# A change to a kernel

A Trainium2 kernel in raw Bass. Each change is traced through the code before it is run; then its result is given, and at the end why.

## The inputs

The reference program's inputs, by name, type and shape:

~~~text
L0_attn_x: float32 [1, 1024, 256]
L0_attn_Wq: float32 [16, 256, 16]
L0_attn_bq: float32 [16, 16]
L0_attn_Wk: float32 [16, 256, 16]
L0_attn_bk: float32 [16, 16]
L0_attn_Wv: float32 [16, 256, 16]
L0_attn_bv: float32 [16, 16]
L0_attn_Wo: float32 [256, 256]
L0_attn_bo: float32 [256]
L0_ffn_router_w: float32 [32, 256]
L0_ffn_router_b: float32 [32]
L0_ffn_gate_w: float32 [32, 192, 256]
L0_ffn_up_w: float32 [32, 192, 256]
L0_ffn_down_w: float32 [32, 256, 192]
L0_ffn_shared_gate_w: float32 [192, 256]
L0_ffn_shared_up_w: float32 [192, 256]
L0_ffn_shared_down_w: float32 [256, 192]
L1_attn_wq: float32 [256, 256]
L1_attn_wk: float32 [256, 256]
L1_attn_wv: float32 [256, 256]
L1_attn_wo: float32 [256, 256]
L1_ffn_w_norm: float32 [256]
L1_ffn_w_router: float32 [256, 32]
L1_ffn_w_gate: float32 [32, 256, 176]
L1_ffn_w_up: float32 [32, 256, 176]
L1_ffn_w_down: float32 [32, 176, 256]
L1_ffn_sw_gate: float32 [256, 704]
L1_ffn_sw_up: float32 [256, 704]
L1_ffn_sw_down: float32 [704, 256]
L1_ffn_w_shared_gate: float32 [256, 1]
~~~

## The kernel

This version passes the check below. Parts that the changes do not touch are left out, as marked.

~~~python
import numpy as np
import concourse.bass as bass
from concourse import mybir
from contextlib import ExitStack
F32 = mybir.dt.float32
BF16 = mybir.dt.bfloat16
I32 = mybir.dt.int32
U32 = mybir.dt.uint32
ALU = mybir.AluOpType
ACT = mybir.ActivationFunctionType
AX = mybir.AxisListType
P = 128
T = 1024
NT = T // P
D = 256
KD = D // P
H = 16
DH = D // H
HG = 4
NG = H // HG
CH = 512
NC = T // CH
TPC = CH // P
E = 32
K = 4
# ... lines 26 to 32 left out
Q_PARTS = (0, 0, 0, 1, 1, 1, 2)
K_PARTS = (0, 1, 2, 0, 1, 2, 0)
# ... lines 35 to 38 left out
KQ = NPROD * DH
NSH = 2
KX = KQ + NSH
# ... lines 42 to 44 left out
HALF = P // 2
FULL = 1
SFULL = tuple(w // P for w in SHARED)
UPC = 2 * FULL + 1
# ... lines 49 to 55 stand in the diff
ROW_RING = 8
OUT_RING = 4
LAG = RING - 1
ROWS_EARLY = ROW_RING + 2 * LAG - 1
W_FIRST = 4
SPARE = 16
QUARTERS = 4
# ... lines 63 to 75 stand in the diff
        out += [(1, b), (1, TPC + b)]
    return out
# ... lines 78 to 91 left out
RB = 3
# ... lines 93 to 142 left out
NORMS = (("attention0a", TPC), ("attention0b", TPC), ("output0", NT), ("experts0", TPC), ("sum0", NT),
         ("attention1", TPC), ("output1", NT), ("experts1", NT), ("sum1", NT))
SCALED = {name: n + 1 for n, (name, _) in enumerate(NORMS)}
NORMED = {name: sum(t for _, t in NORMS[:n]) for n, (name, _) in enumerate(NORMS)}
DVE_PARTS = ((0, 0), (0, 1))
POOL_PARTS = ((1, 0), (1, 1))
# ... lines 149 to 158 left out
    def step(self, ins):
        self.n += 1
        ins.then_inc(self.sem, 1)
    def wait(self, back=0):
        self.eng.wait_ge(self.sem, self.n - back)
    def link(self, ins):
        self.step(ins)
        self.wait()
def build(nc, a, out):
    ctx = ExitStack()
    with ctx:
        sems = {}
        def S(name):
            if name not in sems:
                sems[name] = ctx.enter_context(nc.semaphore(name))
            return sems[name]
# ... lines 175 to 181 left out
        def take_part(eng, L, m, j, part):
            eng.wait_ge(S(f"parts_p{part}_{L}"), 2 * m + j + 1)
            q = qkf(m, j)
            eng.tensor_tensor(q if part == 1 else by_rows(part_of(m, j, 2)), q, by_rows(part_of(m, j, part - 1)),
                              ALU.subtract)\
# ... lines 187 to 193 stand in the diff
        xT = sb("xT", [P, KD, T])
        hb = sb("hb", [P, NT, D])
        identf = sb("identf", [P, P])
        identb = sb("identb", [P, P], BF16)
        mask_q = sb("mask_q", [P, P], BF16)
        before = sb("before", [P, P], BF16)
        ones = sb("ones", [P, P], BF16)
# ... lines 201 to 215 left out
        V = sb("V", [P, NT, H, 32])
# ... lines 217 to 221 left out
        QA = sb("QA", [P, H, T], BF16)
        KA = sb("KA", [P, H, T], BF16)
        X = sb("X", [P, 10240])
# ... lines 225 to 239 left out
        swapped_late = hb[:, :, :].rearrange("p (j c) n -> p j (c n)", j=2)
        cos_late = X[:, PB * 2048:PB * 2048 + T]
        rden = sb("rden", [P, 2, TPC, HG])
# ... lines 243 to 252 stand in the diff
        shout = X[:, 4096:6144].rearrange("p (t n) -> p t n", t=NT)
        Vall = V[:, :, :, :].rearrange("p a b c -> p (a b c)")
        sums = [t.rearrange("p (t n) -> p t n", t=NT) for t in
                (X[:, 6144:8192], X[:, 8192:10240], Vall[:, 0:2048], Vall[:, 2048:4096])]
        onehot = X[:, 8192:9216].rearrange("p (t k e) -> p t k e", t=NT, k=K)
        prod = X[:, 9216:10240].rearrange("p (t k e) -> p t k e", t=NT, k=K)
# ... lines 259 to 276 stand in the diff
        filler = X[:, 7232:7232 + TILES[0]]
        token_rows_i = X[:, 7424:7424 + TILES[0]].bitcast(I32)
# ... lines 279 to 288 stand in the diff
        tixf = sb("tixf", [P, NT, K])
# ... lines 290 to 292 left out
        gsum = sb("gsum", [P, NT])
# ... lines 294 to 309 stand in the diff
        block = ctx.enter_context(nc.Block())
        @block.sync
        def _(sp):
# ... lines 313 to 321 left out
            def row_of(dst, name, sem):
                n = dst.shape[1]
                sp.dma_start(dst[:, :], a[name].rearrange("(o n) -> o n", o=1).broadcast_to([P, n])).then_inc(sem, 16)
# ... lines 325 to 340 left out
            for L in range(2):
# ... lines 342 to 382 left out
                def expert_in(g, e):
                    sp.dma_start(w_ex[:, g % ROW_RING, :], a[f"ex{L}"][bass.ds(e, 1)].rearrange("o p n -> (o p) n"))\
                      .then_inc(S(f"w_{g % ROW_RING}"), 16)
                def rest_in(g, e):
                    at = HALF * (g % 2)
                    sp.dma_start(w_rest[at:at + HALF, g % ROW_RING // 2, :],
                                 a[f"dn{L}"][bass.ds(e, 1)].rearrange("o p n -> (o p) n"))\
                      .then_inc(S(f"w_{g % ROW_RING}"), 16)
                def expert_of(i):
                    return i if L == 1 else sp.value_load(texp_i[0:1, i:i + 1], min_val=0, max_val=E - 1)
                def rows_out():
                    by_token = token_rows[L].rearrange("(t p) n -> p t n", p=P)
                    if L == 0:
                        sp.wait_ge(S("normed"), NORMED["experts0"] + TPC)
# ... lines 397 to 409 stand in the diff
                    if i >= ROW_RING:
                        sp.wait_ge(S("e_down"), g - ROW_RING + 1)
# ... lines 412 to 416 left out
                    elif i >= ROW_RING:
                        sp.wait_ge(S("e_down"), g - ROW_RING + 2)
                    rest_in(g, e)
                even = None
                for i in range(NTILE[L]):
                    if L == 0 and i == W_FIRST:
                        sp.wait_ge(S(f"rows_{W_FIRST - 1}"), 16)
# ... lines 424 to 426 left out
                for x in range(OUT_RING):
                    g = E0[L] + NTILE[L] - 1 - x
                    sp.wait_ge(S(f"written_{g % OUT_RING}"), 16 * uses(g, OUT_RING))
# ... lines 430 to 439 left out
        @block.gpsimd
# ... lines 441 to 447 stand in the diff
            for t in (identf, identb, mask_q):
                ch.step(pool.memset(t[:, :], 0.0))
            for t in (before, ones, ones_row):
                ch.step(pool.memset(t[:, :], 1.0))
            ch.step(pool.memset(upto[:, :, :], 1.0))
            ch.step(pool.iota(iota_e[:, :], pattern=[[1, E]], base=0, channel_multiplier=0,
                              allow_small_or_imprecise_dtypes=True))
# ... lines 455 to 462 stand in the diff
            ch.step(pool.memset(row_limit[0:SPARE, :], 0.0))
            ch.step(pool.iota(spare_row[0:SPARE, :], pattern=[[SPARE, TILES[0]]], base=0, channel_multiplier=1,
                              allow_small_or_imprecise_dtypes=True))
            for t in (identf, identb):
                ch.step(pool.affine_select(out=t[:, :], in_=t[:, :], compare_op=ALU.not_equal, fill=1.0,
                                           base=0, pattern=[[-1, P]], channel_multiplier=1))
            ch.step(pool.affine_select(out=mask_q[:, :], in_=mask_q[:, :], compare_op=ALU.is_ge, fill=-BIG,
                                       base=0, pattern=[[-1, P]], channel_multiplier=1))
# ... lines 471 to 475 left out
            ch.wait()
            pool.memset(empty[:, 0:1], 0.0).then_inc(S("consts"), 1)
            pool.wait_ge(S("consts"), 1)
            for L in range(2):
# ... lines 480 to 497 left out
                for st in range(NG * NSTEP):
# ... lines 499 to 506 left out
                    pool.affine_select(out=block_p, in_=block_p, compare_op=ALU.is_ge, fill=0.0, base=0,
# ... lines 508 to 523 stand in the diff
                        bounds_check=T - 1, oob_is_err=False).then_inc(S(f"rows_{g % ROW_RING}"), 16)
                def rows_to_outs(i):
                    g = E0[L] + i
                    pool.wait_ge(S("e_sb"), g + 1)
                    pool.indirect_dma_start(
                        out=outs[L], out_offset=bass.IndirectOffsetOnAxis(ap=token[L][:, i:i + 1], axis=0),
                        in_=erows[:, g % OUT_RING, :], in_offset=None,
# ... lines 531 to 544 stand in the diff
            pe.wait_ge(S("consts"), 1)
            def turn_out(tag, n):
                return S("xT_act" if n == 0 else "xT_dve"), turned(tag) + KD
            def transposes(tag, src, ready):
                for n in range(NC):
                    pe.wait_ge(*ready[n])
                    for k in range(KD):
# ... lines 552 to 554 left out
                        mm.then_inc(S("turned"), 1)
            for L in range(2):
# ... lines 557 to 696 left out
                def shared_up(u, those=(0, 1)):
# ... lines 698 to 706 left out
                    if those[-1] == 1 or j == SFULL[L]:
                        mm.then_inc(S("s_gu"), 1)
# ... lines 709 to 714 left out
                if L == 0:
                    for j in range(NT):
                        mm = pe.matmul(ps[0:E, 5, 0:1], picked[:, j, :], ones[:, 0:1], start=(j == 0), stop=(j == NT - 1))
                    mm.then_inc(S("counts"), 1)
                for i in range(NT):
                    for j in range(i + 1):
                        mm = pe.matmul(ps[:, 4, i * E:(i + 1) * E], (ones if j < i else before)[:, :],
# ... lines 722 to 742 stand in the diff
                                               parts[:, i, k, :, :].rearrange("p a n -> p (a n)"),
                                               start=(i == 0 and k == 0), stop=(i == NT - 1 and k == K - 1))
# ... lines 745 to 754 stand in the diff
                        pe.wait_ge(S("sh_sb"), NT * L + i - 1)
                    for j in range(nsc):
                        mm = pe.matmul(ps[:, shared_bank(L, i), 0:D], actv[:, j, i * P:(i + 1) * P], w_sdn[:, j, :],
                                       start=(j == 0), stop=(j == nsc - 1))
                    mm.then_inc(S("sh_down"), 1)
# ... lines 760 to 766 stand in the diff
                        pe.wait_ge(S("rowsT"), g - 1)
# ... lines 768 to 777 stand in the diff
                    for m in range(UPC):
# ... lines 779 to 785 stand in the diff
                    r = g % ROW_RING
                    pe.wait_ge(S("e_act"), 2 * g + 2)
                    if g >= 2:
                        pe.wait_ge(S("e_sb"), g - 1)
                    pe.matmul(ps[:, 6 + g % 2, 0:D], eact[:, g % RING, 0:P], w_ex[:, r, KD * UPC * P:EW],
                              start=True, stop=False)
                    mm = pe.matmul(ps[:, 6 + g % 2, 0:D], eact[:, g % RING, P:2 * P], w_rest[:, r // 2, :],
                                   start=False, stop=True)
                    mm.then_inc(S("e_down"), 1)
# ... lines 795 to 807 stand in the diff
                    shared_down(i)
        @block.scalar
        def _(act):
            for L in range(2):
                def xT_copy(tag):
                    for k in range(KD):
# ... lines 814 to 819 left out
                        ins.then_inc(S("xT_act"), 1)
# ... lines 821 to 935 left out
                act.wait_ge(S("scaled"), SCALED[f"output{L}"])
                for i in range(NT):
                    norm(i, hb[:, i, :], ps[:, 4 + i // 2, i % 2 * D:(i % 2 + 1) * D])
                act.wait_ge(S("scaled"), SCALED[f"experts{L}"])
# ... lines 940 to 943 left out
                nsc = SFULL[L] + 1
                act.wait_ge(S(f"less_top{L}"), 1 + L)
                nc.scalar.activation(gate[:, :, :], gate[:, :, :], ACT.Exp).then_inc(S(f"gate_exp{L}"), 1)
# ... lines 947 to 953 stand in the diff
                            act.wait_ge(S("in_tile"), 1)
                        for i in range(NT):
                            for k in range(K):
                                ins = nc.scalar.activation(parts[:, i, k, 0, :], (in_tile if L == 0 else onehot)[:, i, k, :],
                                                           ACT.Copy, scale=float(i * P + (k - K) * T))
                            ins.then_inc(S("token_hi"), 1)
# ... lines 960 to 967 left out
                    ins.then_inc(S("s_silu"), 1)
                def shared_out(tiles):
                    for i in tiles:
                        act.wait_ge(S("sh_down"), i + 1)
                        nc.scalar.activation(shout[:, i, :], ps[:, shared_bank(L, i), 0:D], ACT.Copy)\
                            .then_inc(S("sh_sb"), 1)
# ... lines 974 to 985 stand in the diff
                    act.wait_ge(S("e_up"), g + 1)
                    if g >= RING:
                        act.wait_ge(S("e_act"), 2 * (g - RING + 1))
                    nc.scalar.activation(esilu[:, r, 0:P], ps[:, 2 + r, 0:P], ACT.Silu).then_inc(S("e_silu"), 1)
                    nc.scalar.activation(esilu[HALF:HALF + erest, r, P:2 * P], ps[0:erest, 2 + r, 2 * P:3 * P],
# ... lines 991 to 997 stand in the diff
                if L == 0:
                    shared_out(range(TPC, NT))
                act.wait_ge(S("scaled"), SCALED[f"sum{L}"])
# ... lines 1001 to 1003 left out
        def _(dve):
# ... lines 1005 to 1056 left out
            for L in range(2):
# ... lines 1058 to 1141 left out
                for n, tiles in enumerate(halves):
# ... lines 1143 to 1156 left out
                    if n == NC - 1:
                        v.tensor_tensor(gate[:, :, :], top[:, :, 0:K], top[:, :, 0:1].broadcast_to([P, NT, K]),
                                        ALU.subtract).then_inc(S(f"less_top{L}"), 1)
                    ch.wait()
# ... lines 1161 to 1166 left out
                    with nc.allow_low_precision(reason="zeros and ones"):
                        v.tensor_reduce(picked[:, t0:t1, :], onehot[:, t0:t1].rearrange("p t k e -> p t e k"), AX.X,
# ... lines 1169 to 1175 stand in the diff
                    if j < SFULL[L]:
                        ins = v.tensor_tensor(actv[:, j, n * CH:(n + 1) * CH], ps[:, up_bank(L, u, 1), :],
                                              ssilu[:, u % 2, :], ALU.mult)
                    else:
                        up = slice(HALF, HALF + srest)
                        ins = v.tensor_tensor(actv[0:srest, j, n * CH:(n + 1) * CH], ps[up, up_bank(L, u, 0), :],
                                              ssilu[up, u % 2, :], ALU.mult)
                    ins.then_inc(S(f"s_act{L}"), 1)
# ... lines 1184 to 1193 stand in the diff
                dve.wait_ge(S(f"gate_exp{L}"), 1 + L)
                ch.link(v.tensor_reduce(gsum[:, :], gate[:, :, :] if L == 0 else gall[:, :, :], AX.X, ALU.add))
# ... lines 1196 to 1204 left out
                    shared_mult(1)
                dve.wait_ge(S(f"ranks{L}"), 1)
# ... lines 1207 to 1216 stand in the diff
                    ch.step(v.tensor_scalar(dest[:, :, :], rank, CAP - 0.5, SKIP, ALU.is_gt, ALU.mult))
                    ch.link(v.tensor_scalar(tbeg[:, :], iota_e[:, :], float(CAP), None, ALU.mult))
                    ch.link(v.tensor_tensor(dest[:, :, :], dest[:, :, :], rank, ALU.add))
                    ins = v.tensor_tensor(dest[:, :, :], dest[:, :, :],
                                          tbeg[:, :].rearrange("p (o e) -> p o e", o=1).broadcast_to([P, NT, E]), ALU.add)
                ins.then_inc(S("dest_done"), 1)
                dve.wait_ge(S("dest_done"), L + 1)
                ch.link(v.tensor_tensor(prod[:, :, :, :], onehot[:, :, :, :],
# ... lines 1225 to 1275 stand in the diff
                    for u in range(2, nsc * NC):
                        if u - 2 < QUARTERS:
# ... lines 1278 to 1282 left out
                    def gated(tiles):
                        for i in tiles:
                            dve.wait_ge(S("sh_down"), NT + i + 1)
# ... lines 1286 to 1302 stand in the diff
                    dve.wait_ge(S("e_silu"), 2 * g + 2)
                    if g >= RING:
                        dve.wait_ge(S("e_down"), g - RING + 1)
# ... lines 1306 to 1308 left out
                    at = HALF * (g % 2)
                    v.tensor_tensor(eact[at:at + erest, r, P:2 * P], ps[up, 2 + r, 2 * P:3 * P],
                                    esilu[up, r, P:2 * P], ALU.mult).then_inc(S("e_act"), 1)
# ... lines 1312 to 1330 stand in the diff
                    t0, t1 = tiles[0], tiles[-1] + 1
# ... lines 1332 to 1335 left out
                    if L == 0 and n == 1:
# ... lines 1337 to 1345 stand in the diff
                        ch.step(v.bn_stats(stats[:, i, :], shout[:, i, :]))
# ... lines 1347 to 1371 left out
        fill = [(0, 0)] * (gate.ndim - 1) + [(0, HALF - (gate.shape[-1] - n))]
        both = np.concatenate([gate[..., :n], upw[..., :n], np.pad(gate[..., n:], fill), np.pad(upw[..., n:], fill)],
                              axis=-1)
# ... lines 1375 to 1402 left out
~~~

## The check

Each version is built for the chip and then run in the instruction-level simulator with its race detector on. The run must end, and the outputs must be finite and agree with the reference within bounds. A version can fail by a data race, a semaphore race, a deadlock, NaN or inf, wrong values, a read of memory that it has not written, or a refusal by the build. The simulator fills memory that was never written with NaN and refuses most reads of bytes that still belong to an earlier tile. The race detector takes semaphore waits and drains, with what follows from them, as order. Queue order serves between TensorE's matmuls and transposes, except in the row-tile case below; on another engine it does not order a compute instruction's write after an earlier compute instruction's read, whatever the distance. It also counts as data races, when nothing orders them, two engines on one PSUM bank and 32-partition quadrant, reads included; two matmuls from different row tiles of one tiling mode into one bank and quadrant; and two Pool instructions in which different Q7 cores both read or both write the same 16 partitions, the cores being counted from each operand's start partition. A wait on an engine's compute instruction covers its earlier compute instructions. Most reads of SBUF or PSUM bytes last written under another tensor's name are refused, padding included.

## Change 1, to the kernel above

~~~diff
--- before.py
+++ after.py
@@ -49,7 +49,8 @@
 EW = KD * UPC * P + D
 SHARED_AT = (0, NC * (SFULL[0] + 1))
 TILES = (64, 32)
-NTILE = (E + (K * T - E) // P, E)
+NROWT = K * T // P
+NTILE = (NROWT + E - 1, E)
 E0 = (0, NTILE[0])
 NR = (E, E + 1)
 RING = 4
@@ -63,13 +64,14 @@
 QT = NT // QUARTERS
 def uses(g, ring):
     return g // ring + 1
+def rows_before(i):
+    return min(i, NROWT - 1) + 1
 def turn_before(i):
     return 0 if i == 0 else min(2 * i - 1, i + LAG)
 def copy_before(i):
     return min(2 * i + 1, i + LAG)
-SLOTS_AT = D
-GATES_AT = D + K
-W = D + 2 * K
+GATES_AT = D
+W = D + K
 def exp_steps():
     out = [(0, b) for b in range(TPC)]
     for b in range(TPC):
@@ -187,7 +189,7 @@
                .then_inc(left(L, m, j, part)[0], 1)
         def sb(name, shape, dt=F32):
             return ctx.enter_context(nc.sbuf_tensor(name, shape, dt))
-        token_rows = [nc.dram_tensor(f"token_rows{L}", (T, W), F32).ap() for L in range(2)]
+        token_rows = [nc.dram_tensor(f"token_rows{L}", (T, D), F32).ap() for L in range(2)]
         outs = [nc.dram_tensor(f"outs{L}", (K * T + SPARE * TILES[0], D), F32).ap() for L in range(2)]
         xres = sb("xres", [P, NT, D])
         xn = sb("xn", [P, NT, W])
@@ -243,10 +245,14 @@
         mx = sb("mx", [P, 2, NT, HG])
         nb = sb("nb", [P, NT, NSH, HG], BF16)
         mT = sb("mT", [NSH * HG, T], BF16)
-        acts = QA[:, :, :].rearrange("p h t -> p (h t)").bitcast(F32)
+        QAf = QA[:, :, :].rearrange("p h t -> p (h t)").bitcast(F32)
+        acts = (hb[:, :, :].rearrange("p t n -> p (t n)"), QAf)
         KAf = KA[:, :, :].rearrange("p h t -> p (h t)").bitcast(F32)
         erows = X[:, 0:OUT_RING * D].rearrange("p (r n) -> p r n", r=OUT_RING)
-        rowsT = X[:, 1024:2048].rearrange("p (r k n) -> p r k n", r=RING, k=KD)
+        rowsT_all = QAf.rearrange("p (k n) -> p k n", k=KD)
+        rowsT_ring = X[:, 1024:2048].rearrange("p (r k n) -> p r k n", r=RING, k=KD)
+        def rowsT(L, i):
+            return rowsT_all[:, :, i * P:(i + 1) * P] if L == 0 else rowsT_ring[:, i % RING, :, :]
         eact = X[:, 2048:3072].rearrange("p (r n) -> p r n", r=RING)
         esilu = X[:, 3072:4096].rearrange("p (r n) -> p r n", r=RING)
         ssilu = X[:, 3072:4096].rearrange("p (r n) -> p r n", r=2)
@@ -259,18 +265,14 @@
         Vf = V[:, :, :, :].rearrange("p a b c -> p (a b c)")
         w_ex = KAf[:, 0:ROW_RING * EW].rearrange("p (r n) -> p r n", r=ROW_RING)
         w_rest = X[:, 6144:6144 + ROW_RING // 2 * D].rearrange("p (r n) -> p r n", r=ROW_RING // 2)
-        rows = Vf[:, 0:ROW_RING * W].rearrange("p (r n) -> p r n", r=ROW_RING)
+        rows = Vf[:, 0:ROW_RING * D].rearrange("p (r n) -> p r n", r=ROW_RING)
         at_place = Vf[:, 0:2048].bitcast(BF16).rearrange("p (t k n) -> p t k n", t=NT, k=K)
-        def token_parts(L):
-            return Vf[:, 2048:2048 + NT * K * TILES[L]].bitcast(BF16)\
-                .rearrange("p (t k a n) -> p t k a n", t=NT, k=K, a=2)
-        in_tile = X[:, 9216:10240].bitcast(BF16).rearrange("p (t k n) -> p t k n", t=NT, k=K)
+        token_parts = Vf[:, 2048:2048 + NT * K * NROWT].bitcast(BF16).rearrange("p (t k a n) -> p t k a n", t=NT, k=K, a=2)
+        in_tile = X[:, 9216:9728].bitcast(BF16).rearrange("p (t k n) -> p t k n", t=NT, k=K)
         empty = sb("empty", [P, D])
-        own_first = sb("own_first", [P, TILES[0]])
-        mine = Vf[:, ROW_RING * W:ROW_RING * (W + K)].rearrange("p (r k) -> p r k", r=ROW_RING)
-        egate = Vf[:, ROW_RING * (W + K):ROW_RING * (W + K + 1)]
+        lane = sb("lane", [P, 1])
         token = [sb(f"token{L}", [P, TILES[L]], I32) for L in range(2)]
-        row_of_slot = [sb(f"row_of_slot{L}", [P, TILES[L]], I32) for L in range(2)]
+        row_of_slot = [sb(f"row_of_slot{L}", [P, NROWT], I32) for L in range(2)]
         row_limit = sb("row_limit", [P, 1])
         spare_row = sb("spare_row", [P, TILES[0]])
         token_less = X[:, 7168:7168 + TILES[0]]
@@ -279,10 +281,26 @@
         iota_e = sb("iota_e", [P, E])
         iota_t = sb("iota_t", [P, TILES[0]])
         iota_p = sb("iota_p", [P, P], BF16)
-        after_end = sb("after_end", [E, TILES[0]], BF16)
+        seg = X[:, 1024:1280].rearrange("p (a n) -> p a n", a=4)
+        seg_of = X[0:E, 1280:1536].rearrange("p (a n) -> p a n", a=4)
+        ones_f = X[:, 1536:1664]
+        less_T = X[0:NROWT, 1664:1792]
+        row_tile = X[:, 1792:1856]
+        row_tile_is = X[0:NROWT, 1856:1920]
+        in_seg = X[:, 1920:1984]
+        upto_c = X[0:E, 1984:2048]
+        seg_row = X[:, 7616:7680]
+        seg_at = X[0:1, 7680:7744].bitcast(I32)
+        span = X[0:E, 7744:7746]
+        span_i = X[0:E, 7746:7748].bitcast(I32)
+        span_t = X[0:E, 7748:7750]
+        seg_n = X[0:E, 7750:7751]
+        has = X[0:E, 7751:7752]
+        seg_range = X[0:E, 7752:7754]
+        tile_less = X[0:E, 7754:7755]
+        is_seg = X[0:E, 7756:7820]
         upto = sb("upto", [E, 2, E], BF16)
         upto_n = sb("upto_n", [E, 2 * E], BF16)
-        lev = sb("lev", [P, NT])
         lg = sb("lg", [P, NT, E + 1])
         top = sb("top", [P, NT, 8])
         tix = sb("tix", [P, NT, 8], U32)
@@ -294,16 +312,13 @@
         sgate = sb("sgate", [P, NT])
         exp_of_one = sb("exp_of_one", [P, 1])
         cnt = sb("cnt", [E, 1])
-        levels = sb("levels", [E, NT])
-        ntile = sb("ntile", [E, 1])
         tbeg = sb("tbeg", [P, E])
-        tend = sb("tend", [E, 1])
         dest = sb("dest", [P, NT, E])
         slot = sb("slot", [P, NT, K])
         slot_i = X[:, 7488:7488 + NT * K].bitcast(I32).rearrange("p (t k) -> p t k", t=NT)
         place_i = X[:, 7296:7296 + NT * K].bitcast(I32).rearrange("p (t k) -> p t k", t=NT)
         tile_i = X[:, 7328:7328 + NT * K].bitcast(I32).rearrange("p (t k) -> p t k", t=NT)
-        place = X[:, 7360:7360 + NT * K // 2].bitcast(BF16).rearrange("p (t k) -> p t k", t=NT)
+        place = X[:, 7360:7360 + NT * K].rearrange("p (t k) -> p t k", t=NT)
         tile_no = X[:, 7392:7392 + NT * K].rearrange("p (t k) -> p t k", t=NT)
         texp_i = X[0:1, 7552:7552 + TILES[0]].bitcast(I32)
         ps = ctx.enter_context(nc.psum_tensor("ps", [P, 8, CH], F32))
@@ -397,13 +412,11 @@
                         sp.wait_ge(S("normed_dve"), TPC)
                     else:
                         sp.wait_ge(S("xn_f1"), NT)
-                    sp.dma_start(by_token[:, :, 0:D], xn[:, :, 0:D]).then_inc(S("rows_out"), 16)
-                    sp.wait_ge(S(f"slot_no{L}"), 1)
-                    sp.dma_start(by_token[:, :, D:W], xn[:, :, D:W]).then_inc(S("rows_out"), 16)
+                    sp.dma_start(by_token, xn[:, :, 0:D]).then_inc(S("rows_out"), 16)
                 sp.wait_ge(S(f"attn_proj{L}"), NT)
                 if L == 0:
                     rows_out()
-                    sp.wait_ge(S("tile_expert"), 1)
+                    sp.wait_ge(S("segments"), 1)
                 def weights_in(i):
                     g = E0[L] + i
                     e = expert_of(i)
@@ -441,7 +454,7 @@
         def _(pool):
             ch = Chain(pool, S("pool_own"))
             ch.step(pool.memset(empty[:, :], 0.0))
-            ch.step(pool.iota(own_first[:, :], pattern=[[P, TILES[0]]], base=0, channel_multiplier=1,
+            ch.step(pool.iota(lane[:, :], pattern=[[0, 1]], base=0, channel_multiplier=1,
                               allow_small_or_imprecise_dtypes=True))
             ch.step(pool.memset(row_limit[:, :], float(T)))
             ch.step(pool.memset(spare_row[:, :], float(2 * T)))
@@ -455,8 +468,6 @@
             ch.step(pool.iota(iota_t[:, :], pattern=[[1, TILES[0]]], base=0, channel_multiplier=0,
                               allow_small_or_imprecise_dtypes=True))
             ch.step(pool.iota(iota_p[:, :], pattern=[[1, P]], base=0, channel_multiplier=0,
-                              allow_small_or_imprecise_dtypes=True))
-            ch.step(pool.iota(lev[:, :], pattern=[[P, NT]], base=0, channel_multiplier=0,
                               allow_small_or_imprecise_dtypes=True))
             ch.wait()
             pool.memset(empty[:, 0:1], 0.0).then_inc(S("empty"), 1)
@@ -508,16 +519,19 @@
                                        pattern=[[0, HG], [1, P]], channel_multiplier=-1).then_inc(S(f"masked{L}"), 1)
                 pool.wait_ge(S(f"attn_proj{L}"), NT)
                 f = SFULL[L]
-                pool.memset(acts[HALF:P, f * T:(f + 1) * T], 0.0).then_inc(S("zero_rest"), 1)
+                if L == 0:
+                    pool.memset(ones_f, 1.0).then_inc(S("zero_rest"), 1)
+                    pool.wait_ge(S("scaled"), SCALED["experts0"])
+                    pool.wait_ge(S("zero_rest"), 1)
+                pool.memset(acts[L][HALF:P, f * T:(f + 1) * T], 0.0).then_inc(S("zero_rest"), 1)
                 pool.memset(w_sdn[HALF:P, f, :], 0.0).then_inc(S("zero_rest"), 1)
                 for x in range(2):
                     no = HALF * (1 - x)
                     pool.memset(eact[no:no + HALF, x::2, P:2 * P], 0.0).then_inc(S("zero_rest"), 1)
                 def rows_in(i):
-                    g = E0[L] + i
+                    g = NROWT * L + i
                     if i >= ROW_RING:
                         pool.wait_ge(S("e_tr"), g - ROW_RING + 1)
-                        pool.wait_ge(S("e_pick"), g - ROW_RING + 1)
                     pool.indirect_dma_start(
                         out=rows[:, g % ROW_RING, :], out_offset=None, in_=token_rows[L],
                         in_offset=bass.IndirectOffsetOnAxis(ap=row_of_slot[L][:, i:i + 1], axis=0),
@@ -531,14 +545,16 @@
                         bounds_check=K * T + SPARE * TILES[0] - 1, oob_is_err=False)\
                         .then_inc(S(f"written_{g % OUT_RING}"), 16)
                 pool.wait_ge(S("tokens"), L + 1)
-                pool.wait_ge(S("rows_out"), 32 * (L + 1))
+                pool.wait_ge(S("rows_out"), 16 * (L + 1))
                 for i in range(ROWS_EARLY):
                     rows_in(i)
                 if L == 1:
                     pool.wait_ge(S("outs_zero"), 16 * K)
                 for i in range(NTILE[L]):
-                    if i + ROWS_EARLY < NTILE[L]:
+                    if i + ROWS_EARLY < NROWT:
                         rows_in(i + ROWS_EARLY)
+                    if i == 0:
+                        pool.wait_ge(S("places"), L + 1)
                     rows_to_outs(i)
         @block.tensor
         def _(pe):
@@ -722,21 +738,25 @@
                                        picked[:, j, :], start=(j == 0), stop=(j == i))
                 mm.then_inc(S(f"ranks{L}"), 1)
                 if L == 0:
-                    pe.wait_ge(S("upto_n"), 1)
-                    pe.matmul(ps[:, 5, E:2 * E], ones[0:E, :], upto_n[:, 0:E], start=True, stop=True)
-                    pe.matmul(ps[0:E, 5, 2 * E:2 * E + 1], upto_n[:, E:2 * E], ones[0:E, 0:1], start=True, stop=True)\
+                    pe.wait_ge(S("upto"), 1)
+                    pe.wait_ge(S("zero_rest"), 1)
+                    pe.matmul(ps[:, 5, E:2 * E], ones_f[0:E, :], upto_c[:, 0:E], start=True, stop=True)
+                    pe.matmul(ps[0:E, 5, 2 * E:2 * E + 1], upto_c[:, 0:E], ones_f[0:E, 0:1], start=True, stop=True)\
                       .then_inc(S("begins"), 1)
                     shared_up(0, (1,))
-                    pe.wait_ge(S("after_end"), 1)
-                    pe.matmul(ps[0:1, 5, P:P + TILES[0]], ones[0:E, 0:1], after_end[:, :], start=True, stop=True)\
-                      .then_inc(S("texp_ps"), 1)
+                    pe.wait_ge(S("upto"), 2)
+                    for x in range(2):
+                        mm = pe.matmul(ps[0:E, 5, 2 * E + 1 + x:2 * E + 2 + x], upto_n[:, E * x:E * (x + 1)], ones[0:E, 0:1],
+                                       start=True, stop=True)
+                    mm.then_inc(S("begins"), 1)
                     shared_up(1)
                 def list_tokens():
-                    wide = 2 * TILES[L]
-                    parts = token_parts(L)
+                    wide = 2 * NROWT
+                    parts = token_parts
                     for q in range(QUARTERS):
                         pe.wait_ge(S("token_hi"), NT * L + QT * (q + 1))
-                        pe.wait_ge(S("listed"), 2 * QUARTERS * L + 2 * (q + 1))
+                        pe.wait_ge(S("token_lo"), QUARTERS * L + q + 1)
+                        pe.wait_ge(S("at_place"), QUARTERS * L + q + 1)
                         for i in range(QT * q, QT * (q + 1)):
                             for k in range(K):
                                 mm = pe.matmul(ps[:, 5, 2 * P:2 * P + wide], at_place[:, i, k, :],
@@ -745,10 +765,15 @@
                     mm.then_inc(S("token_ps"), 1)
                 for u in range(2, nsc * NC):
                     shared_up(u)
+                    if L == 0 and u == 2:
+                        pe.wait_ge(S("seg_of"), 1)
+                        pe.wait_ge(S("dest_done"), 1)
+                        pe.matmul(ps[:, 4, 0:4 * TILES[0]], ones_f[0:E, :], seg_of.rearrange("p a n -> p (a n)"),
+                                  start=True, stop=True).then_inc(S("seg_ps"), 1)
                     if u == LIST_AFTER[L]:
                         list_tokens()
-                actv = acts[:, 0:nsc * T].rearrange("p (c t) -> p c t", c=nsc)
-                pe.wait_ge(S("zero_rest"), 4 * (L + 1))
+                actv = acts[L][:, 0:nsc * T].rearrange("p (c t) -> p c t", c=nsc)
+                pe.wait_ge(S("zero_rest"), 1 + 4 * (L + 1))
                 def shared_down(i):
                     pe.wait_ge(S(f"s_act{L}"), nsc * (i // TPC + 1))
                     if i >= 2:
@@ -760,7 +785,7 @@
                 for i in range(TPC):
                     shared_down(i)
                 def e_transpose(i):
-                    g = E0[L] + i
+                    g = NROWT * L + i
                     r = g % ROW_RING
                     pe.wait_ge(S(f"rows_{r}"), 16 * uses(g, ROW_RING))
                     if g >= 2:
@@ -768,10 +793,17 @@
                     for k in range(KD):
                         mm = pe.transpose(ps[:, g % 2, k * P:(k + 1) * P], rows[:, r, k * P:(k + 1) * P], identf[:, :])
                     mm.then_inc(S("e_tr"), 1)
+                def place_lists():
+                    pe.wait_ge(S("less"), 1)
+                    pe.transpose(ps[0:NROWT, 4, 0:P], token_less[:, 0:NROWT], identf[:, :]).then_inc(S("lists_ps"), 1)
+                    pe.wait_ge(S("lists_in"), 2)
+                    pe.matmul(ps[:, 4, P:P + TILES[0]], less_T, row_tile_is, start=True, stop=True).then_inc(S("lists_ps"), 1)
                 def e_up(i):
                     g = E0[L] + i
                     r = g % ROW_RING
-                    pe.wait_ge(S("rowsT"), g + 1)
+                    pe.wait_ge(S("rowsT"), NROWT * L + rows_before(i))
+                    if L == 0:
+                        at = pe.value_load(seg_at[0:1, i:i + 1], min_val=0, max_val=(NROWT - 1) * P)
                     pe.wait_ge(S(f"w_{r}"), 32 * uses(g, ROW_RING))
                     if g >= RING:
                         pe.wait_ge(S("e_act"), 2 * (g - RING + 1))
@@ -779,7 +811,8 @@
                         for k in range(KD):
                             col = (k * UPC + m) * P
                             mm = pe.matmul(ps[:, 2 + g % RING, m * P:(m + 1) * P], w_ex[:, r, col:col + P],
-                                           rowsT[:, g % RING, k, :], start=(k == 0), stop=(k == KD - 1))
+                                           rowsT_all[:, k, bass.ds(at, P)] if L == 0 else rowsT(L, i)[:, k, :],
+                                           start=(k == 0), stop=(k == KD - 1))
                     mm.then_inc(S("e_up"), 1)
                 def e_down(i):
                     g = E0[L] + i
@@ -795,13 +828,17 @@
                 pe.wait_ge(S("dest_done"), L + 1)
                 pe.wait_ge(S(f"s_act{L}"), nsc * NC)
                 pe.wait_ge(S("sh_sb"), NT * L + TPC)
+                if L == 0:
+                    pe.wait_ge(S("segments"), 1)
                 turned_to = 0
                 for i in range(NTILE[L] + LAG):
                     if i < NTILE[L]:
-                        while turned_to <= min(turn_before(i), NTILE[L] - 1):
+                        while turned_to <= min(turn_before(i), NROWT - 1):
                             e_transpose(turned_to)
                             turned_to += 1
                         e_up(i)
+                    if L == 0 and i == 1:
+                        place_lists()
                     if i >= LAG:
                         e_down(i - LAG)
                 for i in range(TPC, NT):
@@ -947,7 +984,7 @@
                 if L == 1:
                     nc.scalar.activation(gall[:, :, :], gall[:, :, :], ACT.Exp).then_inc(S(f"gate_exp{L}"), 1)
                     nc.scalar.activation(sgate[:, :], lg[:, :, E], ACT.Tanh, scale=0.5).then_inc(S("sgate"), 1)
-                parts = token_parts(L)
+                parts = token_parts
                 for u in range(nsc * NC):
                     if u == 2:
                         if L == 0:
@@ -974,12 +1011,12 @@
                 if L == 0:
                     shared_out(range(TPC))
                 def e_tile(i):
-                    g = E0[L] + i
+                    g = NROWT * L + i
                     act.wait_ge(S("e_tr"), g + 1)
-                    if g >= RING:
-                        act.wait_ge(S("e_up"), g - RING + 1)
-                    nc.scalar.activation(rowsT[:, g % RING, :, :].rearrange("p k n -> p (k n)"),
-                                         ps[:, g % 2, 0:D], ACT.Copy).then_inc(S("rowsT"), 1)
+                    if L == 1 and i >= RING:
+                        act.wait_ge(S("e_up"), E0[1] + i - RING + 1)
+                    nc.scalar.activation(rowsT(L, i), ps[:, g % 2, 0:D].rearrange("p (k n) -> p k n", k=KD), ACT.Copy)\
+                        .then_inc(S("rowsT"), 1)
                 def e_silu(i):
                     g = E0[L] + i
                     r = g % RING
@@ -991,7 +1028,7 @@
                                          ACT.Silu).then_inc(S("e_silu"), 1)
                 copied_to = 0
                 for i in range(NTILE[L]):
-                    while copied_to <= min(copy_before(i), NTILE[L] - 1):
+                    while copied_to <= min(copy_before(i), NROWT - 1):
                         e_tile(copied_to)
                         copied_to += 1
                     e_silu(i)
@@ -1169,7 +1206,7 @@
                                         ALU.add).then_inc(S(f"picked{L}"), 1)
                 srest, erest = SHARED[L] - SFULL[L] * P, HALF
                 nsc = SFULL[L] + 1
-                actv = acts[:, 0:nsc * T].rearrange("p (c t) -> p c t", c=nsc)
+                actv = acts[L][:, 0:nsc * T].rearrange("p (c t) -> p c t", c=nsc)
                 def shared_mult(u):
                     n, j = divmod(u, nsc)
                     dve.wait_ge(S("s_silu"), SHARED_AT[L] + u + 1)
@@ -1184,10 +1221,9 @@
                 if L == 0:
                     dve.wait_ge(S("counts"), 1)
                     ch.link(v.tensor_copy(cnt[:, :], ps[0:E, 5, 0:1]))
-                    ch.link(v.tensor_scalar(levels[:, :], lev[0:E, :], cnt[:, 0:1], None, ALU.is_lt))
-                    ch.link(v.tensor_reduce(ntile[:, :], levels[:, :], AX.X, ALU.add))
-                    v.tensor_scalar(upto_n[:, :], upto[:, :, :].rearrange("p a e -> p (a e)"), ntile[:, 0:1], None,
-                                    ALU.mult).then_inc(S("upto_n"), 1)
+                    v.tensor_scalar(upto_c, upto[:, :, :].rearrange("p a e -> p (a e)"), cnt[:, 0:1], None, ALU.mult)\
+                     .then_inc(S("upto"), 1)
+                    ch.link(v.tensor_scalar(has, cnt[:, :], 1.0, None, ALU.min))
                 else:
                     v.tensor_tensor(gall[:, :, :], lg[:, :, 0:E], top[:, :, 0:1].broadcast_to([P, NT, E]),
                                     ALU.subtract).then_inc(S("less_top1"), 1)
@@ -1207,10 +1243,16 @@
                 rank = ps[:, 4, 0:NT * E].rearrange("p (t e) -> p t e", t=NT)
                 if L == 0:
                     dve.wait_ge(S("begins"), 1)
-                    ch.step(v.tensor_scalar(tbeg[:, :], ps[:, 5, E:2 * E], float(P), None, ALU.mult))
-                    ch.link(v.tensor_copy(tend[:, :], ps[0:E, 5, 2 * E:2 * E + 1]))
-                    v.tensor_scalar(after_end[:, :], iota_t[0:E, :], tend[:, 0:1], None, ALU.is_ge)\
-                     .then_inc(S("after_end"), 1)
+                    ch.step(v.tensor_copy(span[:, 0:1], ps[0:E, 5, 2 * E:2 * E + 1]))
+                    ch.link(v.tensor_copy(tbeg[:, :], ps[:, 5, E:2 * E]))
+                    ch.link(v.scalar_tensor_tensor(span[:, 1:2], span[:, 0:1], -1.0, cnt[:, :], ALU.add, ALU.add))
+                    ch.link(v.tensor_copy(span_i, span))
+                    ch.link(v.tensor_scalar(span_i, span_i, 7, None, ALU.arith_shift_right))
+                    ch.link(v.tensor_copy(span_t, span_i))
+                    ch.link(v.scalar_tensor_tensor(seg_n, span_t[:, 1:2], 1.0, span_t[:, 0:1], ALU.add, ALU.subtract))
+                    ch.link(v.tensor_tensor(seg_n, seg_n, has, ALU.mult))
+                    v.tensor_scalar(upto_n[:, :], upto[:, :, :].rearrange("p a e -> p (a e)"), seg_n, None, ALU.mult)\
+                     .then_inc(S("upto"), 1)
                     ins = v.tensor_tensor(dest[:, :, :], rank,
                                           tbeg[:, :].rearrange("p (o e) -> p o e", o=1).broadcast_to([P, NT, E]), ALU.add)
                 else:
@@ -1225,51 +1267,89 @@
                                         dest[:, :, :].rearrange("p t (o e) -> p t o e", o=1)
                                         .broadcast_to([P, NT, K, E]), ALU.mult))
                 ch.link(v.tensor_reduce(slot[:, :, :], prod[:, :, :, :], AX.X, ALU.add))
-                v.tensor_copy(xn[:, :, SLOTS_AT:GATES_AT], slot[:, :, :]).then_inc(S(f"slot_no{L}"), 1)
-                parts = token_parts(L)
+                parts = token_parts
                 def token_lo(q):
                     those = slice(QT * q, QT * (q + 1))
                     v.tensor_scalar(parts[:, those, :, 1, :], (in_tile if L == 0 else onehot)[:, those, :, :],
-                                    own_first[:, 0:1], None, ALU.mult).then_inc(S("listed"), 1)
+                                    lane[:, 0:1], None, ALU.mult).then_inc(S("token_lo"), 1)
                 def at_places(q):
-                    those = slice(QT * q, QT * (q + 1))
-                    v.tensor_tensor(at_place[:, those, :, :],
-                                    iota_p[:, :].rearrange("p (a b n) -> p a b n", a=1, b=1).broadcast_to([P, QT, K, P]),
-                                    place[:, those, :].rearrange("p t (k o) -> p t k o", o=1)
-                                    .broadcast_to([P, QT, K, P]), ALU.is_equal).then_inc(S("listed"), 1)
+                    for i in range(QT * q, QT * (q + 1)):
+                        for k in range(K):
+                            ins = v.tensor_scalar(at_place[:, i, k, :], iota_p[:, :], place[:, i, k:k + 1], None, ALU.is_equal)
+                    ins.then_inc(S("at_place"), 1)
                 def tokens():
-                    n = TILES[L]
+                    n = NROWT
                     less, fill, token_row = token_less[:, 0:n], filler[:, 0:n], token_rows_i[:, 0:n]
                     dve.wait_ge(S("token_ps"), L + 1)
                     ch.link(v.tensor_copy(fill, ps[:, 5, 2 * P + n:2 * P + 2 * n]))
-                    ch.link(v.tensor_tensor(less, ps[:, 5, 2 * P:2 * P + n], fill, ALU.add))
-                    ch.link(v.scalar_tensor_tensor(fill, less, 0.0, spare_row[:, 0:n], ALU.is_equal, ALU.mult))
-                    ch.link(v.scalar_tensor_tensor(token[L][:, :], less, float(K * T), fill, ALU.add, ALU.add))
-                    ch.step(v.tensor_scalar(token_row, token[L][:, :], T - 1, None, ALU.bitwise_and))
-                    ch.link(v.tensor_scalar(fill, less, 0.0, row_limit[:, 0:1], ALU.is_equal, ALU.mult))
-                    v.tensor_tensor(row_of_slot[L][:, :], token_row, fill, ALU.add).then_inc(S("tokens"), 1)
-                if L == 0:
-                    dve.wait_ge(S("texp_ps"), 1)
-                    v.tensor_scalar(texp_i[:, :], ps[0:1, 5, P:P + TILES[0]], float(E - 1), None, ALU.min)\
-                     .then_inc(S("tile_expert"), 1)
+                    v.tensor_tensor(less, ps[:, 5, 2 * P:2 * P + n], fill, ALU.add).then_inc(S("less"), 1)
+                    dve.wait_ge(S("less"), L + 1)
+                    if L == 0:
+                        ch.link(v.tensor_scalar(token_row, less, float(K * T), None, ALU.add))
+                        v.tensor_scalar(row_of_slot[0][:, :], token_row, T - 1, None, ALU.bitwise_and).then_inc(S("tokens"), 1)
+                    else:
+                        ch.link(v.scalar_tensor_tensor(fill, less, 0.0, spare_row[:, 0:n], ALU.is_equal, ALU.mult))
+                        v.scalar_tensor_tensor(token[L][:, 0:n], less, float(K * T), fill, ALU.add, ALU.add)\
+                         .then_inc(S("places"), 1)
+                        dve.wait_ge(S("places"), 2)
+                        ch.step(v.tensor_scalar(token_row, token[L][:, 0:n], T - 1, None, ALU.bitwise_and))
+                        ch.link(v.tensor_scalar(fill, less, 0.0, row_limit[:, 0:1], ALU.is_equal, ALU.mult))
+                        v.tensor_tensor(row_of_slot[L][:, :], token_row, fill, ALU.add).then_inc(S("tokens"), 1)
+                def segments_of():
+                    dve.wait_ge(S("begins"), 2)
+                    ch.link(v.tensor_copy(seg_range, ps[0:E, 5, 2 * E + 1:2 * E + 3]))
+                    ch.step(v.tensor_tensor(tile_less, span_t[:, 0:1], seg_range[:, 0:1], ALU.subtract))
+                    ch.link(v.tensor_scalar(is_seg, iota_t[0:E, :], seg_range[:, 0:1], None, ALU.is_ge))
+                    ch.link(v.scalar_tensor_tensor(is_seg, iota_t[0:E, :], seg_range[:, 1:2], is_seg, ALU.is_lt, ALU.mult))
+                    for x, one in enumerate((span[:, 0:1], span[:, 1:2], tile_less, lane[0:E, 0:1])):
+                        ins = v.tensor_scalar(seg_of[:, x, :], is_seg, one, None, ALU.mult)
+                        if x < 3:
+                            ch.step(ins)
+                    ch.wait()
+                    ins.then_inc(S("seg_of"), 1)
+                def segments():
+                    dve.wait_ge(S("seg_ps"), 1)
+                    ch.link(v.tensor_copy(seg.rearrange("p a n -> p (a n)"), ps[:, 4, 0:4 * TILES[0]]))
+                    ch.step(v.tensor_copy(texp_i[:, :], seg[0:1, 3, :]))
+                    ch.link(v.tensor_tensor(row_tile, seg[:, 2, :], iota_t[:, :], ALU.add))
+                    v.tensor_scalar(seg_at, row_tile[0:1, :], float(P), float((NROWT - 1) * P), ALU.mult, ALU.min)\
+                     .then_inc(S("segments"), 1)
+                def places():
+                    v.tensor_scalar(row_tile_is, row_tile[0:NROWT, :], lane[0:NROWT, 0:1], None, ALU.is_equal)\
+                     .then_inc(S("lists_in"), 1)
+                    ch.link(v.tensor_scalar(seg_row, row_tile, float(P), lane[:, 0:1], ALU.mult, ALU.add))
+                    ch.step(v.tensor_tensor(in_seg, seg_row, seg[:, 0, :], ALU.is_ge))
+                    ch.link(v.tensor_tensor(seg_row, seg_row, seg[:, 1, :], ALU.is_le))
+                    ch.link(v.tensor_tensor(in_seg, in_seg, seg_row, ALU.mult))
+                    ch.link(v.scalar_tensor_tensor(filler, in_seg, 0.0, spare_row[:, :], ALU.is_equal, ALU.mult))
+                    dve.wait_ge(S("lists_ps"), 1)
+                    v.tensor_copy(less_T, ps[0:NROWT, 4, 0:P]).then_inc(S("lists_in"), 1)
+                    dve.wait_ge(S("lists_ps"), 2)
+                    ch.link(v.tensor_tensor(seg_row, ps[:, 4, P:P + TILES[0]], in_seg, ALU.mult))
+                    v.scalar_tensor_tensor(token[0][:, :], seg_row, float(K * T), filler, ALU.add, ALU.add)\
+                     .then_inc(S("places"), 1)
+                if L == 0:
                     ch.link(v.tensor_copy(slot_i, slot[:, :, :]))
                     ch.step(v.tensor_scalar(place_i, slot_i, P - 1, None, ALU.bitwise_and))
                     ch.link(v.tensor_scalar(tile_i, slot_i, 7, None, ALU.arith_shift_right))
                     ch.step(v.tensor_copy(place, place_i))
                     ch.link(v.tensor_copy(tile_no, tile_i))
-                    v.tensor_tensor(in_tile, iota_t[:, :].rearrange("p (a b n) -> p a b n", a=1, b=1)
-                                    .broadcast_to([P, NT, K, TILES[0]]),
-                                    tile_no.rearrange("p t (k o) -> p t k o", o=1).broadcast_to([P, NT, K, TILES[0]]),
+                    v.tensor_tensor(in_tile, iota_t[:, 0:NROWT].rearrange("p (a b n) -> p a b n", a=1, b=1)
+                                    .broadcast_to([P, NT, K, NROWT]),
+                                    tile_no.rearrange("p t (k o) -> p t k o", o=1).broadcast_to([P, NT, K, NROWT]),
                                     ALU.is_equal).then_inc(S("in_tile"), 1)
+                    segments_of()
                     dve.wait_ge(S("in_tile"), 1)
                     for q in range(QUARTERS):
                         token_lo(q)
                         at_places(q)
+                    segments()
                     shared_mult(0)
                     shared_mult(1)
                     tokens()
                     shared_mult(2)
                     shared_mult(3)
+                    places()
                 else:
                     ch.link(v.scalar_tensor_tensor(place, tixf[:, :, :], float(-CAP), slot[:, :, :],
                                                    ALU.mult, ALU.add))
@@ -1286,17 +1366,6 @@
                             v.scalar_tensor_tensor(shout[:, i, :], ps[:, shared_bank(L, i), 0:D], sgate[:, i:i + 1], hb[:, i, :],
                                                    ALU.mult, ALU.add).then_inc(S("sh_sb"), 1)
                     gated(range(TPC))
-                def e_pick(i):
-                    g = E0[L] + i
-                    r = g % ROW_RING
-                    dve.wait_ge(S(f"rows_{r}"), 16 * uses(g, ROW_RING))
-                    v.scalar_tensor_tensor(mine[:, r, :], rows[:, r, SLOTS_AT:GATES_AT], own_first[:, i:i + 1],
-                                           rows[:, r, GATES_AT:W], ALU.is_equal, ALU.mult).then_inc(S("e_pick"), 1)
-                def e_gate(i):
-                    g = E0[L] + i
-                    dve.wait_ge(S("e_pick"), g + 1)
-                    v.tensor_reduce(egate[:, g % ROW_RING:g % ROW_RING + 1], mine[:, g % ROW_RING, :], AX.X, ALU.add)\
-                     .then_inc(S("e_gate"), 1)
                 def e_mult(i):
                     g = E0[L] + i
                     r = g % RING
@@ -1312,19 +1381,12 @@
                 def e_out(i):
                     g = E0[L] + i
                     dve.wait_ge(S("e_down"), g + 1)
-                    dve.wait_ge(S("e_gate"), g + 1)
                     if g >= OUT_RING:
                         dve.wait_ge(S(f"written_{g % OUT_RING}"), 16 * uses(g - OUT_RING, OUT_RING))
-                    v.tensor_scalar(erows[:, g % OUT_RING, :], ps[:, 6 + g % 2, 0:D],
-                                    egate[:, g % ROW_RING:g % ROW_RING + 1], None, ALU.mult).then_inc(S("e_sb"), 1)
-                picked_to = 0
+                    v.tensor_copy(erows[:, g % OUT_RING, :], ps[:, 6 + g % 2, 0:D]).then_inc(S("e_sb"), 1)
                 for i in range(NTILE[L] + LAG):
-                    while picked_to <= min(copy_before(i), NTILE[L] - 1):
-                        e_pick(picked_to)
-                        picked_to += 1
                     if i < NTILE[L]:
                         e_mult(i)
-                        e_gate(i)
                     if i >= LAG:
                         e_out(i - LAG)
                 for n, tiles in enumerate(halves):
@@ -1337,9 +1399,15 @@
                         dve.wait_ge(S("sh_sb"), NT)
                     for k in range(K):
                         dve.wait_ge(S(f"sum_in_{n}_{k}"), 16 * (L + 1))
-                        ins = v.tensor_tensor(shout[:, t0:t1, :], shout[:, t0:t1, :], sums[k][:, t0:t1, :], ALU.add)
-                        if k < K - 1:
-                            ch.link(ins)
+                        if k >= 1:
+                            ch.wait()
+                        for i in tiles:
+                            ins = v.scalar_tensor_tensor(shout[:, i, :], sums[k][:, i, :],
+                                                         xn[:, i, GATES_AT + k:GATES_AT + k + 1], shout[:, i, :],
+                                                         ALU.mult, ALU.add)
+                            if k < K - 1 or i < t1 - 1:
+                                ch.step(ins)
+                    ch.wait()
                     ins.then_inc(S(f"summed{L}"), 1)
                     dve.wait_ge(S(f"summed{L}"), n + 1)
                     for i in tiles:
~~~

### Trace

1. Hunks in order.
- Constants: `NROWT = K*T//P` = 32; `NTILE` goes from (63, 32) to (63, 32), since 32+31 = 63. `E0[1]` stays 63. `W` = 260.
- DRAM `token_rows` becomes (T, D).
- `acts` for L=0 moves to `hb`; `rowsT_all` takes all of QA for L=0.
- New X views at 1024..2048 and 7616..7820; `in_tile` halves; `token_parts` uses 32 columns; `mine`, `egate`, `own_first`, `lev` go; `lane` comes.
- SP: one `rows_out` DMA per layer; waits `segments`.
- Pool: `ones_f` memset, a `scaled` wait, 32 gathers per layer, `places`.
- PE: fp32 count matmuls, `seg_ps`, `place_lists`, dynamic `rowsT_all` slice.
- ACT: `e_tile` renumbered. DVE: segments, places, gates applied in the final sum.

2. Row geometry. Slots are dense for L=0: expert e owns slots [begin, begin+cnt). Segments per expert: `seg_n = (last>>7) - (first>>7) + 1`, times `has`. The total is at most 32+31 = 63. Segment s multiplies 128 rows of tile `tile(s)`, and `in_seg` gives rows outside [begin, last] their place from `spare_row`.

3. `span`: column 0 is begin, column 1 is begin − 1 + cnt, the last slot. For an empty expert at begin 0, last is −1; −1>>7 is −1 and `has`=0 zeroes the count. Is the shift legal in place on int32? The old code used `arith_shift_right` with 7 on int32 `slot_i`, with a fresh output; in place with the same pattern is elementwise, with K = 2 elements of 4 bytes and complete overlap. `ch.link` waits after each. `span_i` is copied from `span` at X 7744..7746 into 7746..7748; these are disjoint.

4. Precision. `upto_c` is fp32, with `ones_f` fp32: counts to 1024 need fp32, sums to 4096. The output goes to `ps[:, 5, E:2E]`. `ps[0:E,5,64:65]` contracts `upto_c[:,0:E]` as lhsT with `ones_f[0:E,0:1]`. `upto_c` holds `upto[e', e]*cnt[e']` in 64 columns; X 1984..2048 is 64 columns, which fits. Columns 0:E, formerly broadcast to get the begins (old `tbeg`), give begins; the old second half gave ends. Both uses now take 0:E, so both are begins. This matches `span[:,0:1]`. Second phase: `upto_n[:, E*x:E*(x+1)]` gives begin and end of segments, columns 65 and 66, matching the read `2*E+1:2*E+3`. `upto_n` is bf16; `seg_n` ≤ 9, exact.

5. Bank 5. Begins use `start=True` in bank 5 while `counts` is complete and read: `upto` 1 comes after `cnt`. Is DVE still reading bank 5 when PE writes the second phase? PE waits `upto` ≥ 2, after the copies of `span` and `tbeg`, which are linked. `list_tokens` writes bank 5 at columns 256..320 (`wide` = 64) after `token_lo` and `at_place`. DVE's `seg_range` read precedes these in order and is linked. The `tokens` read waits `token_ps`. Thus bank 5 stays serialised.

6. Bank 4. `ranks` fill columns 0..256. `dest` reads `rank`, incrementing `dest_done`; PE waits `dest_done` ≥ 1 before the seg matmul into `ps[:,4,0:256]`. Does PE reach it without a cycle? It stands after `shared_up(2)`. `seg_of` is incremented by DVE before any `shared_mult`. `shared_up(2)` may need `s_act`/`s_silu` of u=0 if banks are double-buffered; the bank wait is among left-out lines. DVE order is: ..., `segments_of`, `token_lo`/`at_places`, `segments()` waiting `seg_ps`, and only then `shared_mult(0)`.

7. Does PE's `shared_up(2)` depend on `shared_mult(0)`? `shared_up` takes u over `nsc*NC`; `up_bank(L,u,x)` is not shown, nor lines 698–706. In the L=1 code, DVE runs `for u in range(2, nsc*NC): if u - 2 < QUARTERS` after two mults at the top, so up to two units precede a mult. If `shared_up(u)` waits for `s_act` ≥ u−1, then u=2 needs `shared_mult(0)`. For L=0, `shared_up(0,(0,))`, `shared_up(0,(1,))`, `shared_up(1)`, `shared_up(2)` cover two units per chunk: u=0 full (gate and up in two banks), u=1 rest (one bank). `SFULL` for L=0 is 1, because exactly `shared_mult(0..3)` are called, so `nsc*NC` = 4. Banks 4 and 5 hold ranks and counts; 0–3, 6 and 7 remain. Chunk 0 takes three, chunk 1 three: six banks for four units. That shape leaves room for `shared_up(2)` and `(3)` with no PSUM reuse.

8. ACT then: `ssilu` has `r=2` and `u % 2`, so silu(2) must await mult 0, but that lies on ACT. `ssilu[:, u%2]` does not hold PE. However ACT runs the `parts` hi copies at `u == 2`, waiting `in_tile`, before the silu of 2; `token_hi` feeds `list_tokens`. If silu(2)'s wait sits after that block, nothing circles. The old order already ran `tokens()` after `shared_mult(1)` with PE `LIST_AFTER[0]`, unseen. The one remaining link is whether `shared_up(2)` carries a wait on `s_act0`; those lines are left out, and the bank count favours none.

9. X overlaps at 1024..2048. `seg`, `ones_f`, `row_tile` live where `rowsT_ring` is used in L=1 only. Are `seg`/`row_tile` last read in `places()`, before L=1? ACT's L=1 write follows `e_tr`, long after. `eact` begins at 2048, `erows` ends at 1024. A clean partition: 1024+256=1280, +256=1536, +128=1664, +128=1792, +64=1856, 1920, 1984, 2048. Attention of L=0 also uses X; `ones_f` is written after `attn_proj0` ≥ NT. DVE writes `upto_c` after `counts`, which follow the projection. X holds no PB tables at this point by the same ordering that lets `w_rest` at 6144 be loaded.

10. The 7168..7820 region: `texp_i` 7552..7616, `seg_row` 7616..7680, `seg_at` 7680..7744, spans to 7756, `is_seg` 7756..7820. `w_rest` ends at 6144+4*256 = 7168. Does `sums[0]` at 6144..8192 overwrite these? Sum loads follow the written outs; `seg_at` is read by PE `value_load` in `e_up` before `e_down`, so covered. `token_less` 7168..7232, `filler` 7232..7296, `place_i` 7296..7328, `tile_i` 7328..7360, `place` 7360..7392, `tile_no` 7392..7424, `token_rows_i` 7424..7488. Disjoint.

11. `filler` hazard: `tokens()` uses `fill` then `places()` rewrites `filler` after `less`; DVE links. PE reads `token_less` in `place_lists` after `less`; L=1's `token_less` rewrite waits `token_ps` 2, later on PE.

12. `hb` as actv for L=0. `hb` is [P,8,256] = 2048 fp32, `nsc*T` = 2048: exact. ACT's norms write `hb` and DVE's `add_normed` reads it; Pool waits `scaled` ≥ `SCALED["experts0"]`. Does DVE or ACT still read `hb` after that? `norm(i, hb…, ps…)` writes hb as scratch before `scaled`. The DVE write in `shared_mult(0)` follows `s_silu`. L=1 uses QAf, with `gated` adding `hb`; hb of L=1 is rewritten by later stages.

13. Does L=0 `rowsT` in QA conflict? QA was read by attention PE before `attn_proj0`; ACT writes after `e_tr`. 2*4096 fp32 = 8192 = 16*1024/2. `rowsT_all[:, :, i*P:...]` max 32*128=4096. L=1 QA attention writes follow `e_up` through the outs and sums.

14. Pipelines. PE waits `rowsT` ≥ min(i,31)+1: segment i reads row tile ≤ i, since each step advances at most one tile. True: s→tile(s) ≤ s. `e_transpose(g)` with g≥2 waits `rowsT` ≥ g−1; at i, `turn_before` ≤ i+3. ACT copies up to `copy_before`. For i=0, ACT copies 0 and 1; PE turns 0; e_up(0); i=1 turns 1 (2i−1=1); copy 1 done before silu(0): PE's e_up(0) needs only copy 0. Before ACT silu(0) it wants `e_tr` ≥ 2, which PE gives at i=1 before e_up(1). Unchanged from before.

15. `place_lists` at i=1: waits `less`, then `lists_in` ≥ 2. DVE `places()` precedes `e_mult(0)`. PE's e_up(0), e_up(1) need no DVE. e_up(0..3) use banks 2..5: bank 4 is e_up(2), later. At i=2 PE writes bank 4; is DVE's read of `ps[:,4,P:P+64]` finished? e_up(2) waits `rowsT`, weights; `e_act` only for g≥4. DVE waits `lists_ps` 2, then reads `ps[:, 4, 128:192]`. Does any printed wait keep PE's e_up(2) behind? `lists_in` covers only `less_T`. The bank of e_up(g) is `2 + g % RING`, g=2 → bank 4, all partitions. ACT's `rowsT` 3 is not tied to DVE's read, and `w_2` comes from SP.

16. Could anything else order it? Turning at i=2 covers tiles to `min(3,5)` = 3: `e_transpose(3)` waits `rowsT` ≥ 2; `e_transpose` waits `rows_r`, from Pool. Pool's `rows_in` up to `ROWS_EARLY` = 8+6−1 = 13 waits `e_tr` only; `places` gates `rows_to_outs(0)`, later than those 13. ACT copies to 3 before silu(1), after silu(0). None needs DVE's read. So PE e_up(2) starts while DVE's `seg_row` read of bank 4 has no ordering: a bank conflict, columns 0..384 against 128..192, so the bytes collide too (m=1 writes 128..256).

17. Does `W_FIRST` = 4 hold weights of tile 2? SP loads tiles 0–3 early; no link to `places`. e_down(i−LAG) begins at i=3, after e_up(2) and e_up(3). The first DVE-dependent wait, `e_act` ≥ 2 in e_down(0), comes too late. The `sh_sb` wait before the loop is ACT's.

18. Remaining: the final sum chains each k behind `ch.wait()`, then steps tiles; gates in `xn` 256..260 are fp32 [P,1] scalars. `place` fp32 suits the `is_equal` scalar. `value_load` on PE, bounded to 3968, keeps `ds(at,128)` inside 4096. Pool writes `ones_f`; DVE has no need of it.

19. Forecast: the riskiest spots are the unseen waits of `shared_up(2)` (a cycle if they demand `s_act0`) and the bank 4 read in `places()`. The second stands on printed lines alone: PE's `e_up(2)` rewrites bank 4 with no wait on DVE's last read there. The expected first failure is a data race on PSUM bank 4.

Verdict before the run: it fails with a data race (chance of passing: 17 in 100).

### Result

The version failed with a data race.

~~~text
PsumBankConflict: PSUM bank conflict (core 0): PE WRITE(ps) and the earlier DVE READ(ps) both use PSUM bank 4, partitions 0-31, and nothing orders them: the earlier instruction is DVE instruction #420 and engine PE is only synchronized with DVE instructions through #419.
Prior Instruction I-10290 : DVE TensorTensor wait:S[lists_ps]>=2 out=[dt.float32@X_set+7616:[[10240, 128], [1, 64]]] in=[dt.float32@ps_set+2176:[[4096, 128], [1, 64]], dt.float32@X_set+1920:[[10240, 128], [1, 64]]] op=AluOpType.mult  update:S[dve_own]++1
Current Instruction I-4016 :  PE Matmult out=[dt.float32@ps_set+2048:[[4096, 128], [1, 128]]] in=[dt.float32@QA_set:R[PE_tmp_4014][[8192, 128], [1, 128]], dt.float32@KA_set+2048:[[8192, 128], [1, 128]]] start_tensor_calc=True stop_tensor_calc=False tile_size=(128, 128) tile_position=(0, 0) 
~~~

## Trying a fix

Steps 15 and 16 found this: instruction #420 is the `seg_row` multiply in `places()`, reading `ps+2176`, bank 4 columns 128..191; the PE write at `ps+2048` is the `m = 0` matmul of `e_up(2)`. PE needs a wait on `places`, whose increment follows that read, before `e_up(2)`.

~~~diff
--- before.py
+++ after.py
@@ -837,4 +837,6 @@
                             e_transpose(turned_to)
                             turned_to += 1
+                        if L == 0 and i == 2:
+                            pe.wait_ge(S("places"), 1)
                         e_up(i)
                     if L == 0 and i == 1:
~~~

The first increment of `places` sits on the DVE instruction after the bank 4 read, so it covers that read. PE has already issued both matmuls of `place_lists()` at `i == 1`, and `places()` needs nothing from `e_up(2)`, so the wait closes no cycle. Bank 5 is already guarded by `less`. The remaining risk is a later fault that this race hid, in the segment values or the final sum; passing is likelier than not. Chance of passing: 77 in 100.

The patched version passed the check.

The pass confirms that the wait on `places` orders `e_up(2)` after the bank 4 read, closes no cycle and leaves no fault that the check finds; the patched version was not run on a chip. This is a cure. It gives up the overlap of `places()` with `e_up(2)` and with the PE work queued behind it. The wait could also stand at the end of `place_lists()`, where it would hold the turns of trip 2 as well.

## Why change 1 failed

The deciding rule is the check's: two engines on one PSUM bank and quadrant need order between them, reads included. Before the change, the last read of the ranks in bank 4 that the printed lines show was the `dest` computation, and PE waited for `dest_done` ahead of the loop; the change added a later DVE reader, of what PE writes inside the loop.

The Trainium skill's PSUM page says that such accesses at the same time raise `PSUM_COLLISION` with wrong data, so on a chip the run would be at risk of that error and of wrong data whenever the two meet in time (not run).

The trace in hindsight. Steps 15 and 16 decided it, and what decides in them holds: `lists_in` stops short of the read, and no wait before `e_up(2)` covers it. Two sentences of step 15 are too broad. "PE's e_up(0), e_up(1) need no DVE" is true only of DVE work from `places()` on, since both read `seg_at`, which DVE writes in `segments()`. "`lists_in` covers only `less_T`" leaves out its other increment, on the write of `row_tile_is`; neither increment covers the `seg_row` read.

Step 17's "The first DVE-dependent wait, `e_act` ≥ 2" is false: `place_lists` already waits for `less` and for `lists_in` at 2; `e_act` is the first such wait after the `seg_row` read. Step 18's "chains each k behind `ch.wait()`" is false for k = 0: the code has `if k >= 1`, with one more wait after the loop. Step 3's "K = 2 elements" is false as written: `K` is 4 in this kernel, and the two elements are the columns of `span_i`; the conclusion drawn there does not depend on it.

Steps 7 and 8 guessed at left-out `shared_up` and bank lines; since PE reached `e_up(2)`, the first run already settled that doubt about a cycle. Steps 9, 10 and 12 also rested partly on left-out lines, and the run of the patched version raised no failure there.

To carry over. When a change borrows a PSUM bank inside a software-pipelined loop, find the next instruction on any engine that uses that bank and quadrant, and check that it is ordered after the borrowed result's last reader, by its own wait or through others, and not just after an earlier instruction of that reader's engine.
